# The last output group split into two column parts of one full ring round each, in place of four pairs of half a ring, with the tensor engine's tail written as a loop

A Trainium2 kernel in raw Bass, reviewed for correctness before it was run.

## The reference

~~~python
import numpy as np
import jax
import jax.numpy as jnp
def _softmax(x, axis=-1):
    return jax.nn.softmax(x, axis=axis)
def _gelu(x):
    return jax.nn.gelu(x, approximate=True)
def _silu(x):
    return jax.nn.silu(x)
def _sigmoid(x):
    return jax.nn.sigmoid(x)
def _layernorm(x, axis=-1, eps=1e-05):
    m = jnp.mean(x, axis=axis, keepdims=True)
    v = jnp.var(x, axis=axis, keepdims=True)
    return (x - m) / jnp.sqrt(v + eps)
def _scatter_add(tgt, idx, src, axis=0):
    return tgt.at[idx].add(src)
def _segment_sum(src, seg, n):
    return jax.ops.segment_sum(src, seg, n)
kernel_name = 'mk_adj_preln_d1_adj_r2_d9f50c'
def setup_inputs(seed: int=0):
    np.random.seed(seed)
    _w = jnp.asarray
    def _rec_inputs():
        import jax
        import jax.numpy as jnp
        _gk = jax.random.key(seed)
        x = -0.000929 + 1 * jax.random.normal(jax.random.fold_in(_gk, 1), (8192, 64), jnp.float32)
        _a = jax.random.bernoulli(jax.random.fold_in(_gk, 2), 0.000488281, (8192, 8192))
        _a = jnp.logical_or(_a, jnp.swapaxes(_a, -1, -2))
        _a = jnp.logical_or(_a, jnp.eye(8192, dtype=bool))
        _af = _a.astype(jnp.float32)
        adj = _af
        return (x, adj)
    x, adj = _rec_inputs()
    def _L0_gnn_setup():
        import jax, jax.numpy as jnp
        import numpy as np
        N = 8192
        D_IN = 64
        D_OUT = 64
        EDGE_P = 0.002
        key = jax.random.key(seed)
        kx, ka, kw = jax.random.split(key, 3)
        X = jax.random.normal(kx, (N, D_IN), dtype=jnp.float32)
        adj = (jax.random.uniform(ka, (N, N)) < EDGE_P).astype(jnp.float32)
        W = jax.random.normal(kw, (D_OUT, 2 * D_IN), dtype=jnp.float32) * (1.0 / np.sqrt(2 * D_IN))
        return {'X': X, 'adj': adj, 'W': W}
    _L0_gnn_all = _L0_gnn_setup()
    _L0_gnn_in = {k: v for k, v in _L0_gnn_all.items() if k in ('W',)}
    del _L0_gnn_all
    return {'x': x, 'adj': adj, 'L0_gnn_W': _L0_gnn_in['W']}
def reference(x, adj, L0_gnn_W):
    import jax
    import jax.numpy as jnp
    def _L0_gnn_ref(X, adj, W):
        import jax, jax.numpy as jnp
        import numpy as np
        N = 8192
        D_IN = 64
        D_OUT = 64
        EDGE_P = 0.002
        deg = jnp.sum(adj, axis=1, keepdims=True)
        nb_agg = adj @ X / jnp.maximum(deg, 1.0)
        X_cat = jnp.concatenate([X, nb_agg], axis=1)
        out = X_cat @ W.T
        return jax.nn.relu(out)
    h = jnp.maximum(_layernorm(x, axis=-1), 0.0)
    x = x + _L0_gnn_ref(h, adj, L0_gnn_W)
    return x
_drawn_inputs = setup_inputs
def setup_inputs(seed=0):
    import zlib
    import numpy as np
    out = dict(_drawn_inputs(seed))
    spreads = {}
    factors = {}
    for name, (base, spread) in spreads.items():
        noise = np.random.default_rng([zlib.crc32(name.encode()), seed]).standard_normal(out[name].shape)
        drawn = base * np.exp(spread * noise) if base else spread * noise
        out[name] = jnp.asarray(drawn.astype(out[name].dtype))
    for name, factor in factors.items():
        out[name] = (out[name] * factor).astype(out[name].dtype)
    return out
~~~

## The kernel before

This version passed the check below.

~~~python
import concourse.bass as bass
from concourse import mybir
from contextlib import ExitStack
def gnn_layer(nc: bass.Bass, x: bass.AP, adj: bass.AP, adj_pairs: bass.AP, w: bass.AP, out: bass.AP):
    F32 = mybir.dt.float32
    ALU = mybir.AluOpType
    ACT = mybir.ActivationFunctionType
    AX = mybir.AxisListType
    P = 128
    D = w.shape[1]
    NT = x.shape[1] // D
    RING = adj.shape[1]
    SLOT = adj.shape[3]
    NG, _, C = out.shape
    ROUNDS = adj.shape[0]
    NP = ROUNDS * RING // (NG - 1)
    REUSE = NP // RING
    DIRECT = 2
    PAIRS = C // P
    PP = REUSE * RING // PAIRS
    PPR = RING // PP
    DIRECT_PAIR = 1
    LEAD = 4
    CH = 4
    CT = NT // CH
    CW = CT * D
    BPC = CW // C
    MPB = C // P
    EPS = 1e-5
    STEPS = 4
    ctx = ExitStack()
    with ctx:
        def sb(name, shape):
            return ctx.enter_context(nc.sbuf_tensor(name, shape, F32))
        def bank(name):
            return ctx.enter_context(nc.psum_tensor(name, [P, C], F32))
        def sem(name):
            return ctx.enter_context(nc.semaphore(name))
        ring = sb("ring", [P, RING, SLOT])
        acc = sb("acc", [P, SLOT])
        proj = sb("proj", [P, NT * D])
        h_t = sb("h_t", [P, NT * D])
        x_t = sb("x_t", [P, NT * D])
        agg_sb = sb("agg_sb", [P, C])
        deg_sb = sb("deg_sb", [P, C])
        ident = sb("ident", [P, P])
        ones = sb("ones", [P, D])
        w1 = sb("w1", [P, P])
        w2 = sb("w2", [P, P])
        neg_mean = sb("neg_mean", [P, NT])
        var = sb("var", [P, NT])
        std = sb("std", [P, NT])
        rstd = sb("rstd", [P, NT])
        corr = sb("corr", [P, NT])
        SQ_SLOT, H_SLOT, X_SLOT = RING - 5, RING - 4, RING - 2
        flat = ring[:, :, :].rearrange("p s c -> p (s c)")
        x_n = flat[:, X_SLOT * SLOT:X_SLOT * SLOT + NT * D]
        h_n = flat[:, H_SLOT * SLOT:H_SLOT * SLOT + NT * D]
        sq = flat[:, SQ_SLOT * SLOT:SQ_SLOT * SLOT + 2 * CW]
        agg = bank("agg")
        deg = bank("deg")
        x_tr = [bank(f"x_tr{i}") for i in range(BPC)]
        h_tr = [bank(f"h_tr{i}") for i in range(BPC)]
        p_mm = [bank(f"p_mm{i}") for i in range(BPC)]
        root = x_tr[0]
        x_landed = [sem(f"x_landed{c}") for c in range(CH)]
        w_landed = sem("w_landed")
        slot_landed = [sem(f"slot_landed{s}") for s in range(RING)]
        w_zeroed = sem("w_zeroed")
        ident_zeroed = sem("ident_zeroed")
        consts_ready = sem("consts_ready")
        ln_chain = sem("ln_chain")
        centred = sem("centred")
        squared = sem("squared")
        var_ready = sem("var_ready")
        std_ready = sem("std_ready")
        h_ready = sem("h_ready")
        x_transposed = sem("x_transposed")
        h_transposed = sem("h_transposed")
        projected = sem("projected")
        x_t_ready = sem("x_t_ready")
        h_t_ready = sem("h_t_ready")
        proj_ready = sem("proj_ready")
        pieces_used = sem("pieces_used")
        pieces_added = sem("pieces_added")
        acc_read = sem("acc_read")
        deg_ready = sem("deg_ready")
        root_ready = sem("root_ready")
        agg_read = sem("agg_read")
        finish_chain = sem("finish_chain")
        out_ready = sem("out_ready")
        out_stored = sem("out_stored")
        block = ctx.enter_context(nc.Block())
        def landed(rounds):
            return rounds * 16 + 16
        @block.sync
        def _(sp):
            for c in range(CH):
                sp.dma_start(x_n[:, c * CW:(c + 1) * CW], x[:, c * CW:(c + 1) * CW]).then_inc(x_landed[c], 16)
            for k in range(RING):
                if k == SQ_SLOT:
                    sp.wait_ge(var_ready, CH)
                if k == H_SLOT:
                    sp.wait_ge(h_transposed, CH * BPC)
                if k == X_SLOT:
                    sp.wait_ge(x_transposed, CH * BPC)
                sp.dma_start(ring[:, k, :], adj[0, k]).then_inc(slot_landed[k], 16)
            def reload(k, before, src):
                sp.wait_ge(pieces_used, before + (k + 1))
                sp.wait_ge(pieces_added, before + (k + 1))
                sp.dma_start(ring[:, k, :], src).then_inc(slot_landed[k], 16)
            with sp.Fori(1, ROUNDS) as r:
                for k in range(RING):
                    reload(k, r * RING - RING, adj[r, k])
            with sp.Fori(0, REUSE) as r:
                for k in range(RING):
                    reload(k, r * RING + (ROUNDS - 1) * RING, adj_pairs[r, k])
        @block.gpsimd
        def _(pool):
            nc.gpsimd.memset(w1[:, :], 0.0)
            nc.gpsimd.memset(w2[:, :], 0.0).then_inc(w_zeroed, 1)
            nc.gpsimd.memset(ones[:, :], 1.0)
            nc.gpsimd.memset(ident[:, :], 0.0).then_inc(ident_zeroed, 1)
            pool.wait_ge(ident_zeroed, 1)
            nc.gpsimd.affine_select(out=ident[:, :], in_=ident[:, :], compare_op=ALU.not_equal, fill=1.0, base=0,
                                    pattern=[[-1, P]], channel_multiplier=1).then_inc(consts_ready, 1)
        @block.scalar
        def _(act):
            act.wait_ge(w_zeroed, 1)
            for half in range(2):
                q = slice(half * D, (half + 1) * D)
                act.dma_start(w1[q, q], w[0:D, :]).then_inc(w_landed, 16)
                act.dma_start(w2[q, q], w[D:2 * D, :]).then_inc(w_landed, 16)
            def square(c):
                act.wait_ge(centred, c + 1)
                if c >= 2:
                    act.wait_ge(var_ready, c - 1)
                nc.scalar.activation(sq[:, c % 2 * CW:(c % 2 + 1) * CW], h_n[:, c * CW:(c + 1) * CW],
                                     ACT.Square).then_inc(squared, 1)
            def root_of_var(c):
                act.wait_ge(var_ready, c + 1)
                nc.scalar.activation(std[:, c * CT:(c + 1) * CT], var[:, c * CT:(c + 1) * CT],
                                     ACT.Sqrt).then_inc(std_ready, 1)
            def copy_out(c, filled, banks, dst, done):
                for b in range(BPC):
                    act.wait_ge(filled, c * BPC + b + 1)
                    at = c * CW + b * C
                    nc.scalar.copy(dst[:, at:at + C], banks[b][:, :]).then_inc(done, 1)
            def x_out(c):
                copy_out(c, x_transposed, x_tr, x_t, x_t_ready)
            def h_out(c):
                copy_out(c, h_transposed, h_tr, h_t, h_t_ready)
            def p_out(c):
                copy_out(c, projected, p_mm, proj, proj_ready)
            square(0)
            x_out(0)
            square(1)
            root_of_var(0)
            square(2)
            root_of_var(1)
            h_out(0)
            p_out(0)
            x_out(1)
            square(3)
            root_of_var(2)
            h_out(1)
            p_out(1)
            x_out(2)
            root_of_var(3)
            h_out(2)
            p_out(2)
            x_out(3)
            h_out(3)
            p_out(3)
            def copy_aggregate(pieces, n, width):
                act.wait_ge(pieces_used, pieces)
                nc.scalar.copy(agg_sb[:, 0:width], agg[:, 0:width]).then_inc(agg_read, 1)
                act.wait_ge(out_ready, n + 1)
            with act.Fori(0, NG - 1) as g:
                copy_aggregate(g * NP + NP, g, C)
                act.dma_start(out[g], x_t[:, bass.ts(g, C)]).then_inc(out_stored, 16)
            with act.Fori(0, PAIRS) as pair:
                copy_aggregate(pair * PP + ((NG - 1) * NP + PP), pair + (NG - 1), P)
                act.dma_start(out[NG - 1][:, bass.ts(pair, P)],
                              x_t[:, bass.ds(pair * P + (NG - 1) * C, P)]).then_inc(out_stored, 16)
            act.wait_ge(out_stored, 16 * (NG - 1 + PAIRS))
        @block.vector
        def _(dve):
            chain = [0]
            def step(ins):
                chain[0] += 1
                ins.then_inc(ln_chain, 1)
                dve.wait_ge(ln_chain, chain[0])
            def view(t, c):
                return t[:, c * CW:(c + 1) * CW].rearrange("p (t f) -> p t f", f=D)
            def over_features(t, c):
                return t[:, c * CT:(c + 1) * CT].unsqueeze(2).to_broadcast([P, CT, D])
            def centre(c):
                dve.wait_ge(x_landed[c], 16)
                m = neg_mean[:, c * CT:(c + 1) * CT]
                step(nc.vector.tensor_reduce(m, view(x_n, c), AX.X, ALU.add))
                step(nc.vector.tensor_scalar(m, m, -1.0 / D, None, ALU.mult))
                nc.vector.tensor_tensor(view(h_n, c), view(x_n, c), over_features(neg_mean, c),
                                        ALU.add).then_inc(centred, 1)
            def variance(c):
                dve.wait_ge(squared, c + 1)
                v = var[:, c * CT:(c + 1) * CT]
                s = sq[:, c % 2 * CW:(c % 2 + 1) * CW].rearrange("p (t f) -> p t f", f=D)
                step(nc.vector.tensor_reduce(v, s, AX.X, ALU.add))
                nc.vector.tensor_scalar(v, v, 1.0 / D, EPS, ALU.mult, ALU.add).then_inc(var_ready, 1)
            def normalise(c):
                dve.wait_ge(std_ready, c + 1)
                q = slice(c * CT, (c + 1) * CT)
                step(nc.vector.reciprocal(rstd[:, q], std[:, q]))
                step(nc.vector.tensor_tensor(corr[:, q], rstd[:, q], rstd[:, q], ALU.mult))
                step(nc.vector.tensor_tensor(corr[:, q], corr[:, q], var[:, q], ALU.mult))
                step(nc.vector.tensor_scalar(corr[:, q], corr[:, q], -0.5, 1.5, ALU.mult, ALU.add))
                step(nc.vector.tensor_tensor(rstd[:, q], rstd[:, q], corr[:, q], ALU.mult))
                nc.vector.scalar_tensor_tensor(view(h_n, c), view(h_n, c), 0.0, over_features(rstd, c),
                                               ALU.max, ALU.mult).then_inc(h_ready, 1)
            centre(0)
            centre(1)
            variance(0)
            centre(2)
            normalise(0)
            variance(1)
            centre(3)
            normalise(1)
            variance(2)
            normalise(2)
            variance(3)
            normalise(3)
            def add_pieces(first, stop, pieces, direct, slot, rounds, before):
                for k in range(first, min(stop, pieces - direct)):
                    s, r = (slot + k) % RING, (slot + k) // RING
                    dve.wait_ge(slot_landed[s], landed(rounds + r))
                    if k == 0:
                        continue
                    if k > 1:
                        dve.wait_ge(pieces_added, before + k)
                    so_far = ring[:, slot, :] if k == 1 else acc[:, :]
                    through = (2 if k == 1 else 1) + (direct if k == pieces - direct - 1 else 0)
                    nc.vector.tensor_tensor(acc[:, :], so_far, ring[:, s, :], ALU.add).then_inc(pieces_added, through)
            def finish(n, width, columns):
                tmp, here = deg_sb[:, 0:width], x_t[:, columns]
                dve.wait_ge(deg_ready, n + 1)
                nc.vector.tensor_scalar(tmp, deg[:, 0:width], 1.0, None, ALU.max).then_inc(finish_chain, 1)
                dve.wait_ge(finish_chain, n * STEPS + 1)
                nc.vector.reciprocal(tmp, tmp).then_inc(finish_chain, 1)
                dve.wait_ge(finish_chain, n * STEPS + 2)
                dve.wait_ge(agg_read, n + 1)
                nc.vector.tensor_tensor(tmp, agg_sb[:, 0:width], tmp, ALU.mult).then_inc(finish_chain, 1)
                dve.wait_ge(finish_chain, n * STEPS + 3)
                dve.wait_ge(root_ready, n + 1)
                nc.vector.tensor_tensor(tmp, tmp, root[:, 0:width], ALU.add).then_inc(finish_chain, 1)
                dve.wait_ge(finish_chain, n * STEPS + 4)
                nc.vector.scalar_tensor_tensor(here, tmp, 0.0, here, ALU.max, ALU.add).then_inc(out_ready, 1)
            add_pieces(0, LEAD, NP, DIRECT, 0, 0, 0)
            with dve.Fori(0, NG - 2) as g:
                add_pieces(LEAD, NP, NP, DIRECT, 0, g * REUSE, g * NP)
                dve.wait_ge(acc_read, g + 1)
                add_pieces(0, LEAD, NP, DIRECT, 0, g * REUSE + REUSE, g * NP + NP)
                finish(g, C, bass.ts(g, C))
            add_pieces(LEAD, NP, NP, DIRECT, 0, (NG - 2) * REUSE, (NG - 2) * NP)
            dve.wait_ge(acc_read, NG - 1)
            add_pieces(0, LEAD, PP, DIRECT_PAIR, 0, ROUNDS, (NG - 1) * NP)
            finish(NG - 2, C, bass.ts(NG - 2, C))
            for pair in range(PAIRS):
                n, slot, rounds = NG - 1 + pair, pair % PPR * PP, ROUNDS + pair // PPR
                add_pieces(LEAD, PP, PP, DIRECT_PAIR, slot, rounds, ROUNDS * RING + pair * PP)
                if pair < PAIRS - 1:
                    dve.wait_ge(acc_read, n + 1)
                    slot, rounds = (pair + 1) % PPR * PP, ROUNDS + (pair + 1) // PPR
                    add_pieces(0, LEAD, PP, DIRECT_PAIR, slot, rounds, ROUNDS * RING + (pair + 1) * PP)
                finish(n, P, bass.ds((NG - 1) * C + pair * P, P))
        @block.tensor
        def _(pe):
            pe.wait_ge(consts_ready, 1)
            def transposes(c, src, banks, done, copied):
                for b in range(BPC):
                    if c >= 1:
                        pe.wait_ge(copied, (c - 1) * BPC + b + 1)
                    for i in range(MPB):
                        at = c * CW + (b * MPB + i) * P
                        last = nc.tensor.transpose(banks[b][:, i * P:(i + 1) * P], src[:, at:at + P], ident[:, :])
                    last.then_inc(done, 1)
            def project(c):
                for b in range(BPC):
                    pe.wait_ge(h_t_ready, c * BPC + b + 1)
                    if c >= 1:
                        pe.wait_ge(proj_ready, (c - 1) * BPC + b + 1)
                    for i in range(MPB):
                        at = c * CW + (b * MPB + i) * P
                        last = nc.tensor.matmul(p_mm[b][:, i * P:(i + 1) * P], h_t[:, at:at + P], w2[:, :],
                                                start=True, stop=True)
                    last.then_inc(projected, 1)
            for c in range(CH):
                pe.wait_ge(x_landed[c], 16)
                transposes(c, x_n, x_tr, x_transposed, x_t_ready)
                pe.wait_ge(h_ready, c + 1)
                transposes(c, h_n, h_tr, h_transposed, h_t_ready)
                if c == 0:
                    pe.wait_ge(w_landed, 64)
                project(c)
            pe.wait_ge(x_t_ready, CH * BPC)
            pe.wait_ge(proj_ready, CH * BPC)
            def sum_up(n, pieces, direct, width, slot, rounds, before, columns):
                tiles = NT // pieces
                def piece(k):
                    return ring[:, (slot + k) % RING, :].rearrange("p (t h c) -> p t h c", t=tiles, h=2)
                def arrived(k):
                    pe.wait_ge(slot_landed[(slot + k) % RING], landed(rounds + (slot + k) // RING))
                def aggregate(k):
                    for t in range(tiles):
                        at = k * tiles + t
                        for half in range(2):
                            last = nc.tensor.matmul(agg[half * D:(half + 1) * D, 0:width],
                                                    proj[:, at * D:(at + 1) * D], piece(k)[:, t, half, :],
                                                    start=(at == 0), stop=(at == NT - 1))
                    last.then_inc(pieces_used, 1)
                def degrees(src, first, final):
                    for t in range(tiles):
                        for half in range(2):
                            last = nc.tensor.matmul(deg[half * D:(half + 1) * D, 0:width], ones[:, :],
                                                    src[:, t, half, :], start=(first and t == 0),
                                                    stop=(final and t == tiles - 1))
                    return last
                for k in range(pieces - 1):
                    arrived(k)
                    if k >= pieces - direct:
                        degrees(piece(k), k == pieces - direct, False)
                    aggregate(k)
                pe.wait_ge(pieces_added, before + pieces)
                nc.tensor.matmul(root[:, 0:width], w1[:, :], h_t[:, columns], start=True,
                                 stop=True).then_inc(root_ready, 1)
                degrees(acc[:, :].rearrange("p (t h c) -> p t h c", t=tiles, h=2), direct == 1,
                        False).then_inc(acc_read, 1)
                arrived(pieces - 1)
                degrees(piece(pieces - 1), False, True).then_inc(deg_ready, 1)
                aggregate(pieces - 1)
                pe.wait_ge(agg_read, n + 1)
            with pe.Fori(0, NG - 1) as g:
                sum_up(g, NP, DIRECT, C, 0, g * REUSE, g * NP, bass.ts(g, C))
            for pair in range(PAIRS):
                sum_up(NG - 1 + pair, PP, DIRECT_PAIR, P, pair % PPR * PP, ROUNDS + pair // PPR,
                       ROUNDS * RING + pair * PP, bass.ds((NG - 1) * C + pair * P, P))
def kernel(x, adj, L0_gnn_W):
    import numpy as np
    import concourse.bacc as bacc
    from concourse import mybir
    from concourse.bass_utils import run_bass_kernel_spmd
    n, d = x.shape
    rows, halves, pairs, ring, pieces = 128, 2, 4, 16, 32
    tiles = n // rows
    groups = tiles // (halves * pairs)
    a = np.asarray(adj).reshape(rows, groups, pairs, halves, rows, tiles)
    whole = a[:, :-1].reshape(rows, groups - 1, pairs, halves, rows, pieces, tiles // pieces)
    last = a[:, -1].reshape(rows, pairs, halves, rows, pieces // pairs, tiles * pairs // pieces)
    arrays = {
        "x": np.ascontiguousarray(np.asarray(x).reshape(rows, tiles * d)),
        "adj": np.ascontiguousarray(whole.transpose(1, 5, 4, 6, 3, 2, 0)).reshape(
            (groups - 1) * pieces // ring, ring, rows, -1),
        "adj_pairs": np.ascontiguousarray(last.transpose(1, 4, 3, 5, 2, 0)).reshape(pieces // ring, ring, rows, -1),
        "w": np.ascontiguousarray(np.asarray(L0_gnn_W).T),
    }
    nc = bacc.Bacc("TRN2", target_bir_lowering=False, num_devices=1)
    aps = {k: nc.dram_tensor(k, v.shape, mybir.dt.from_np(v.dtype), kind="ExternalInput").ap()
           for k, v in arrays.items()}
    out = nc.dram_tensor("out", (groups, halves * d, pairs * rows), mybir.dt.float32, kind="ExternalOutput").ap()
    gnn_layer(nc, aps["x"], aps["adj"], aps["adj_pairs"], aps["w"], out)
    r = run_bass_kernel_spmd(nc, [arrays], core_ids=[0])
    y = r.results[0]["out"].reshape(groups, halves, d, pairs, rows)
    return np.ascontiguousarray(y.transpose(4, 0, 3, 1, 2)).reshape(n, d)
~~~

## The change

The last of the eight groups is processed in smaller column blocks so that the work left after the final adjacency load is short. This version uses two parts of 256 columns, each made of exactly 16 pieces, so every part starts at ring slot 0 and fills one ring round. The slot offset then disappears from `add_pieces` and `sum_up`, and the tensor engine can run the parts as a `Fori` loop. The host packs the last group's adjacency to match, as `adj_parts`.

~~~diff
--- before.py
+++ after.py
@@ -1,8 +1,8 @@
 import concourse.bass as bass
 from concourse import mybir
 from contextlib import ExitStack
-def gnn_layer(nc: bass.Bass, x: bass.AP, adj: bass.AP, adj_pairs: bass.AP, w: bass.AP, out: bass.AP):
+def gnn_layer(nc: bass.Bass, x: bass.AP, adj: bass.AP, adj_parts: bass.AP, w: bass.AP, out: bass.AP):
     F32 = mybir.dt.float32
     ALU = mybir.AluOpType
     ACT = mybir.ActivationFunctionType
     AX = mybir.AxisListType
@@ -15,12 +15,11 @@
     ROUNDS = adj.shape[0]
     NP = ROUNDS * RING // (NG - 1)
     REUSE = NP // RING
     DIRECT = 2
-    PAIRS = C // P
-    PP = REUSE * RING // PAIRS
-    PPR = RING // PP
-    DIRECT_PAIR = 1
+    PARTS = adj_parts.shape[0]
+    PC = C // PARTS
+    DIRECT_PART = 1
     LEAD = 4
     CH = 4
     CT = NT // CH
     CW = CT * D
@@ -111,11 +110,11 @@
                 sp.dma_start(ring[:, k, :], src).then_inc(slot_landed[k], 16)
             with sp.Fori(1, ROUNDS) as r:
                 for k in range(RING):
                     reload(k, r * RING - RING, adj[r, k])
-            with sp.Fori(0, REUSE) as r:
+            with sp.Fori(0, PARTS) as r:
                 for k in range(RING):
-                    reload(k, r * RING + (ROUNDS - 1) * RING, adj_pairs[r, k])
+                    reload(k, r * RING + (ROUNDS - 1) * RING, adj_parts[r, k])
         @block.gpsimd
         def _(pool):
             nc.gpsimd.memset(w1[:, :], 0.0)
             nc.gpsimd.memset(w2[:, :], 0.0).then_inc(w_zeroed, 1)
@@ -178,13 +177,13 @@
                 act.wait_ge(out_ready, n + 1)
             with act.Fori(0, NG - 1) as g:
                 copy_aggregate(g * NP + NP, g, C)
                 act.dma_start(out[g], x_t[:, bass.ts(g, C)]).then_inc(out_stored, 16)
-            with act.Fori(0, PAIRS) as pair:
-                copy_aggregate(pair * PP + ((NG - 1) * NP + PP), pair + (NG - 1), P)
-                act.dma_start(out[NG - 1][:, bass.ts(pair, P)],
-                              x_t[:, bass.ds(pair * P + (NG - 1) * C, P)]).then_inc(out_stored, 16)
-            act.wait_ge(out_stored, 16 * (NG - 1 + PAIRS))
+            with act.Fori(0, PARTS) as part:
+                copy_aggregate(part * RING + ((NG - 1) * NP + RING), part + (NG - 1), PC)
+                act.dma_start(out[NG - 1][:, bass.ts(part, PC)],
+                              x_t[:, bass.ds(part * PC + (NG - 1) * C, PC)]).then_inc(out_stored, 16)
+            act.wait_ge(out_stored, 16 * (NG - 1 + PARTS))
         @block.vector
         def _(dve):
             chain = [0]
             def step(ins):
@@ -229,19 +228,19 @@
             variance(2)
             normalise(2)
             variance(3)
             normalise(3)
-            def add_pieces(first, stop, pieces, direct, slot, rounds, before):
+            def add_pieces(first, stop, pieces, direct, rounds, before):
                 for k in range(first, min(stop, pieces - direct)):
-                    s, r = (slot + k) % RING, (slot + k) // RING
-                    dve.wait_ge(slot_landed[s], landed(rounds + r))
+                    dve.wait_ge(slot_landed[k % RING], landed(rounds + k // RING))
                     if k == 0:
                         continue
                     if k > 1:
                         dve.wait_ge(pieces_added, before + k)
-                    so_far = ring[:, slot, :] if k == 1 else acc[:, :]
+                    so_far = ring[:, 0, :] if k == 1 else acc[:, :]
                     through = (2 if k == 1 else 1) + (direct if k == pieces - direct - 1 else 0)
-                    nc.vector.tensor_tensor(acc[:, :], so_far, ring[:, s, :], ALU.add).then_inc(pieces_added, through)
+                    nc.vector.tensor_tensor(acc[:, :], so_far, ring[:, k % RING, :],
+                                            ALU.add).then_inc(pieces_added, through)
             def finish(n, width, columns):
                 tmp, here = deg_sb[:, 0:width], x_t[:, columns]
                 dve.wait_ge(deg_ready, n + 1)
                 nc.vector.tensor_scalar(tmp, deg[:, 0:width], 1.0, None, ALU.max).then_inc(finish_chain, 1)
@@ -254,26 +253,25 @@
                 dve.wait_ge(root_ready, n + 1)
                 nc.vector.tensor_tensor(tmp, tmp, root[:, 0:width], ALU.add).then_inc(finish_chain, 1)
                 dve.wait_ge(finish_chain, n * STEPS + 4)
                 nc.vector.scalar_tensor_tensor(here, tmp, 0.0, here, ALU.max, ALU.add).then_inc(out_ready, 1)
-            add_pieces(0, LEAD, NP, DIRECT, 0, 0, 0)
+            add_pieces(0, LEAD, NP, DIRECT, 0, 0)
             with dve.Fori(0, NG - 2) as g:
-                add_pieces(LEAD, NP, NP, DIRECT, 0, g * REUSE, g * NP)
+                add_pieces(LEAD, NP, NP, DIRECT, g * REUSE, g * NP)
                 dve.wait_ge(acc_read, g + 1)
-                add_pieces(0, LEAD, NP, DIRECT, 0, g * REUSE + REUSE, g * NP + NP)
+                add_pieces(0, LEAD, NP, DIRECT, g * REUSE + REUSE, g * NP + NP)
                 finish(g, C, bass.ts(g, C))
-            add_pieces(LEAD, NP, NP, DIRECT, 0, (NG - 2) * REUSE, (NG - 2) * NP)
+            add_pieces(LEAD, NP, NP, DIRECT, (NG - 2) * REUSE, (NG - 2) * NP)
             dve.wait_ge(acc_read, NG - 1)
-            add_pieces(0, LEAD, PP, DIRECT_PAIR, 0, ROUNDS, (NG - 1) * NP)
+            add_pieces(0, LEAD, RING, DIRECT_PART, ROUNDS, ROUNDS * RING)
             finish(NG - 2, C, bass.ts(NG - 2, C))
-            for pair in range(PAIRS):
-                n, slot, rounds = NG - 1 + pair, pair % PPR * PP, ROUNDS + pair // PPR
-                add_pieces(LEAD, PP, PP, DIRECT_PAIR, slot, rounds, ROUNDS * RING + pair * PP)
-                if pair < PAIRS - 1:
+            for part in range(PARTS):
+                n, r = NG - 1 + part, ROUNDS + part
+                add_pieces(LEAD, RING, RING, DIRECT_PART, r, r * RING)
+                if part < PARTS - 1:
                     dve.wait_ge(acc_read, n + 1)
-                    slot, rounds = (pair + 1) % PPR * PP, ROUNDS + (pair + 1) // PPR
-                    add_pieces(0, LEAD, PP, DIRECT_PAIR, slot, rounds, ROUNDS * RING + (pair + 1) * PP)
-                finish(n, P, bass.ds((NG - 1) * C + pair * P, P))
+                    add_pieces(0, LEAD, RING, DIRECT_PART, r + 1, (r + 1) * RING)
+                finish(n, PC, bass.ds((NG - 1) * C + part * PC, PC))
         @block.tensor
         def _(pe):
             pe.wait_ge(consts_ready, 1)
             def transposes(c, src, banks, done, copied):
@@ -303,14 +301,14 @@
                     pe.wait_ge(w_landed, 64)
                 project(c)
             pe.wait_ge(x_t_ready, CH * BPC)
             pe.wait_ge(proj_ready, CH * BPC)
-            def sum_up(n, pieces, direct, width, slot, rounds, before, columns):
+            def sum_up(n, pieces, direct, width, rounds, before, columns):
                 tiles = NT // pieces
                 def piece(k):
-                    return ring[:, (slot + k) % RING, :].rearrange("p (t h c) -> p t h c", t=tiles, h=2)
+                    return ring[:, k % RING, :].rearrange("p (t h c) -> p t h c", t=tiles, h=2)
                 def arrived(k):
-                    pe.wait_ge(slot_landed[(slot + k) % RING], landed(rounds + (slot + k) // RING))
+                    pe.wait_ge(slot_landed[k % RING], landed(rounds + k // RING))
                 def aggregate(k):
                     for t in range(tiles):
                         at = k * tiles + t
                         for half in range(2):
@@ -339,35 +337,35 @@
                 degrees(piece(pieces - 1), False, True).then_inc(deg_ready, 1)
                 aggregate(pieces - 1)
                 pe.wait_ge(agg_read, n + 1)
             with pe.Fori(0, NG - 1) as g:
-                sum_up(g, NP, DIRECT, C, 0, g * REUSE, g * NP, bass.ts(g, C))
-            for pair in range(PAIRS):
-                sum_up(NG - 1 + pair, PP, DIRECT_PAIR, P, pair % PPR * PP, ROUNDS + pair // PPR,
-                       ROUNDS * RING + pair * PP, bass.ds((NG - 1) * C + pair * P, P))
+                sum_up(g, NP, DIRECT, C, g * REUSE, g * NP, bass.ts(g, C))
+            with pe.Fori(0, PARTS) as part:
+                sum_up(part + (NG - 1), RING, DIRECT_PART, PC, part + ROUNDS, part * RING + ROUNDS * RING,
+                       bass.ds(part * PC + (NG - 1) * C, PC))
 def kernel(x, adj, L0_gnn_W):
     import numpy as np
     import concourse.bacc as bacc
     from concourse import mybir
     from concourse.bass_utils import run_bass_kernel_spmd
     n, d = x.shape
-    rows, halves, pairs, ring, pieces = 128, 2, 4, 16, 32
+    rows, halves, pairs, ring, pieces, parts = 128, 2, 4, 16, 32, 2
     tiles = n // rows
     groups = tiles // (halves * pairs)
     a = np.asarray(adj).reshape(rows, groups, pairs, halves, rows, tiles)
     whole = a[:, :-1].reshape(rows, groups - 1, pairs, halves, rows, pieces, tiles // pieces)
-    last = a[:, -1].reshape(rows, pairs, halves, rows, pieces // pairs, tiles * pairs // pieces)
+    last = a[:, -1].reshape(rows, parts, pairs // parts, halves, rows, ring, tiles // ring)
     arrays = {
         "x": np.ascontiguousarray(np.asarray(x).reshape(rows, tiles * d)),
         "adj": np.ascontiguousarray(whole.transpose(1, 5, 4, 6, 3, 2, 0)).reshape(
             (groups - 1) * pieces // ring, ring, rows, -1),
-        "adj_pairs": np.ascontiguousarray(last.transpose(1, 4, 3, 5, 2, 0)).reshape(pieces // ring, ring, rows, -1),
+        "adj_parts": np.ascontiguousarray(last.transpose(1, 5, 4, 6, 3, 2, 0)).reshape(parts, ring, rows, -1),
         "w": np.ascontiguousarray(np.asarray(L0_gnn_W).T),
     }
     nc = bacc.Bacc("TRN2", target_bir_lowering=False, num_devices=1)
     aps = {k: nc.dram_tensor(k, v.shape, mybir.dt.from_np(v.dtype), kind="ExternalInput").ap()
            for k, v in arrays.items()}
     out = nc.dram_tensor("out", (groups, halves * d, pairs * rows), mybir.dt.float32, kind="ExternalOutput").ap()
-    gnn_layer(nc, aps["x"], aps["adj"], aps["adj_pairs"], aps["w"], out)
+    gnn_layer(nc, aps["x"], aps["adj"], aps["adj_parts"], aps["w"], out)
     r = run_bass_kernel_spmd(nc, [arrays], core_ids=[0])
     y = r.results[0]["out"].reshape(groups, halves, d, pairs, rows)
     return np.ascontiguousarray(y.transpose(4, 0, 3, 1, 2)).reshape(n, d)
~~~

## The check

The check is the build for the chip, then a run in the instruction-level simulator with its race detector on. The run must end, and the outputs must be finite and agree with the reference within bounds. The ways it can end:

A. it passes
B. a data race: two accesses to the same memory (SBUF, PSUM or DRAM) that nothing orders, a PSUM bank conflict among them
C. a semaphore race: a wait that different increments can meet, or an increment or clear that is not ordered with a wait and can change what the wait sees
D. deadlock or hang: instructions wait on each other for ever, whether the build finds the cycle, the simulator stops, or the run times out
E. NaN or inf turns up in an output or on the way
F. wrong values: finite, but they differ from the reference by more than the check allows
G. a read of memory that was never written or still holds another tile's data, or an access out of bounds
H. the build refuses the kernel: no space, an operand or instruction that the hardware rules do not allow, or a check of the builder such as low-precision accumulation
I. the chip stops the program with an error

## The review, before the run

The numbers are NT=64, RING=16, SLOT=2048, NG=8, C=512, ROUNDS=14, NP=32, REUSE=2, PARTS=2 and PC=256.

**Layout.** `last` has axes (row, part, pair-in-part, half, source row, piece, tile). After `transpose(1, 5, 4, 6, 3, 2, 0)` it is (2, 16, 128, 4·2·2·128), so a slot is 2048 floats and matches SLOT. `sum_up` views a slot as t=4, h=2, c=256 with c=(pair, row). Tile `at = k * tiles + t` agrees with the host's piece·4+t. Columns `part * PC + (NG - 1) * C` cover 3584..4095 of `h_t` and `x_t`, and `bass.ts(part, PC)` covers `out[7]`. Safe.

**Loads.** The tail loop was `Fori(0, REUSE)` and is now `Fori(0, PARTS)`, two trips either way. The waits `r * RING + (ROUNDS - 1) * RING + k + 1` start at 209 and are unchanged. Each slot is loaded 16 times. Part 0 waits for `landed(14)`=240 and part 1 for 256, both exact. A slot has one load in flight at a time.

**pieces_added.** A part adds k=1 (+2), k=2..13 (+1 each) and k=14 (+1 and DIRECT_PART), which is 16. Part 0 goes from 224 to 240 and part 1 to 256. Within part 0, k=13 leaves 238 and k=14 gives 240, so the reload of slot 14 (wait 239) cannot pass before the k=14 add. Slot 15 is read only by the tensor engine; its reload also waits for `pieces_used` 240, and `aggregate(15)` follows `degrees(piece(15))`.

**pieces_used.** 7·32+2·16=256. The scalar engine waits for `part * RING + ((NG - 1) * NP + RING)`, which is 240 and then 256. Correct.

**acc.** The k=1 add of part 0 follows `dve.wait_ge(acc_read, NG - 1)`=7. The one for part 1 follows `acc_read` ≥ 8, which part 0's degree matmuls give. The tensor engine reads `acc` after `before + pieces`, 240 and then 256. The vector engine's read-after-write is held by `pieces_added, before + k`.

**PSUM.**
- `agg`: the next part's first matmul follows `pe.wait_ge(agg_read, n + 1)`.
- `deg`: DIRECT_PART is 1, so no degree matmul comes before the `pieces_added` wait. That count needs the adds k=4..14, which the vector engine issues after `finish` of the previous n.
- `root`: the same chain holds it. The last step of `finish` waits for `finish_chain, n * STEPS + 4`, so the read of `root` has ended before those adds issue.
- `start` is set at `at == 0`, and for degrees on `acc` through `direct == 1`. The two halves write different quadrants, and the Trainium skill's PSUM page limits the clearing to the quadrants written. 256 columns fit in one bank.

**agg_sb and x_t.** The scalar engine waits for `out_ready, n + 1` before its next copy and before the store. The final `out_stored` wait is 16·9=144, with nine stores.

**Deadlock.** While the vector engine waits for `acc_read` 8, the tensor engine needs pieces 0..14 of part 0 and `pieces_added` 240. Those adds are already issued and need only round-14 loads. The round-14 loads need only group 6. The lead adds of part 1 need slots 0..3 of round 15, freed by part 0's own pieces. `finish(7)` needs `agg_read` 8, which needs no later vector work. No cycle.

**Leftovers.** No use of PAIRS, PP, PPR, `slot` or `adj_pairs` remains. SBUF and PSUM allocations do not change.

**Numerics.** Only the grouping of the degree sum changes, and it adds zeros and ones exactly.

**Least trusted.** The new tensor-engine loop: `(part + ROUNDS) * 16 + 16` as a wait value, and a matmul operand at `part * PC + (NG - 1) * C`. The first has the form of `(g * REUSE + 1) * 16 + 16`, already used on this engine. The second combines the scalar engine's existing `bass.ds` offset with the matmul's existing dynamic `bass.ts(g, C)`. On trips 0 and 1 both give the unrolled values.

Chances: A 94%, B 1.5%, C 1%, D 1%, E 0.3%, F 0.7%, G 0.5%, H 0.8%, I 0.2%.
Forecast: A.

## The result

The version passed the check.

## Why

The version passed, so the build, the race detector and the comparison with the reference found nothing. The result does not say which line carries which hazard; what follows is read from the code. None of the slips below was run.

**Wait values.** A part is now exactly one ring round, so its counts move in steps of 16. On the vector engine the k=1 add gives 2, k=2 to 13 give one each, and k=14 gives 1 plus `direct`. That makes 16, so `pieces_added` goes 224, 240, 256.
- The tensor engine waits for `before + pieces` with `part * RING + ROUNDS * RING`, which is 240 and 256.
- The scalar engine waits on `pieces_used` with `part * RING + ((NG - 1) * NP + RING)`, also 240 and 256.
- Had the step been `part * NP`, part 1 would have waited for 272, which neither count ever reaches, and the run would have hung.

**Ring slots.** The `Fori(0, PARTS)` loop reloads each slot twice, for rounds 14 and 15, and the readers wait for `landed(14)`=240 and `landed(15)`=256. A reload needs both `pieces_used` and `pieces_added` at `before + (k + 1)`. Slot 14 in the second trip needs 239. The k=13 add leaves 238, so the reload cannot pass before the add that reads slot 14.

**The degree bank.** This place depends most on the choice `DIRECT_PART = 1`. With it, the loop over `range(pieces - 1)` in `sum_up` issues no degree matmul. The first write to `deg` follows `pe.wait_ge(pieces_added, before + pieces)`. That count needs adds k=4 to 14, which the vector engine issues after the preceding `finish`, where `deg` is read.

With 2, as in the whole groups, a degree matmul of piece 14 would come before that wait. A whole group is covered, because piece 30 lies in its second ring round, whose load needs adds issued after `finish`. A one-round part has no such load. The write to `deg` for part 1 would then be unordered with the read of `deg` in `finish` for part 0.

**acc and root.** The k=1 add of part 1 overwrites `acc`. It follows `dve.wait_ge(acc_read, n + 1)`, which the degree matmuls on `acc` for part 0 give. The matmul into `root` stands behind the same `pieces_added` wait, and `finish` waits on its step that reads `root` before the vector engine goes on. `agg` is held by `pe.wait_ge(agg_read, n + 1)`.

**Layout.** The transposed `last` has axes part, piece, source row, tile, half, pair in part, row. A slot is 4·2·2·128 = 2048 floats, as `SLOT` requires. The kernel's view with t=4, h=2, c=256 reads it in that order, and the output columns follow the same pair-then-row order. Swapping the pair and row axes would have kept the shape of `adj_parts` and given wrong values.

**The new tensor-engine loop.** `part + ROUNDS` and `bass.ds(part * PC + (NG - 1) * C, PC)` are now loop values on that engine. The build accepted them, and on the two trips they equal the constants of an unrolled form.

Left open is whether the two-part split is faster than the four-pair one: no timing is shown.

## On a chip

The pass shows that in the simulator the race detector found nothing and the outputs agreed within the check's bounds; no chip run is shown. The Trainium skill's PSUM page says that two engines on one bank and quadrant at once raise an error and can return wrong data, so the orderings on `deg`, `root` and `agg` matter there as well. By the code these rest on semaphores rather than on timing; fp32 matmul accuracy on the chip is supported by nothing shown.

## The review in hindsight

The forecast was right. The step that decided it was counting `pieces_added` add by add through a part ("k=13 leaves 238 and k=14 gives 240") and setting the totals of `pieces_added` and `pieces_used` against the waits on the tensor, scalar and sync engines. The `deg` paragraph gave the other half: "DIRECT_PART is 1, so no degree matmul comes before the `pieces_added` wait".

One thing could have gone further. The review did not say that the whole groups, with `DIRECT = 2`, are safe for a different reason: the reload of the second ring round. That reason is absent when a block spans one round or less, so with these waits the value 1, which the pairs already had as `DIRECT_PAIR`, is a condition of the new shape too. The review's conclusion does not change.

Its least trusted place, the tensor engine's loop over parts, was a fair choice, since those wait values and that operand offset were new there as run-time values.

## What to carry to other kernels

When a blocking changes how many ring rounds one block spans, recount the increments per block and set them against the wait of every engine, with numbers for each trip. Then ask which orderings came from a reload inside the block, since a block of one round no longer has it. When host packing changes too, trace the axes to the kernel's view, because a swapped pair of axes can keep every shape.
